# A change to a kernel

A Trainium2 kernel in Tile for eight cores. Each change is traced through the code before it is run; then its result is given, and at the end why.

## The inputs

From the reference program:

~~~python
kernel_name = 'mk_prb_d1_jaxref_r4_faa65b'
~~~

The reference program's inputs, by name, type and shape, before any split over the cores:

~~~text
L0_attn_x: bfloat16 [16, 512, 256]
L0_attn_Wq: bfloat16 [512, 256]
L0_attn_Wkv_down: bfloat16 [64, 256]
L0_attn_Wk_up: bfloat16 [512, 64]
L0_attn_Wv_up: bfloat16 [512, 64]
L0_attn_Wo: bfloat16 [256, 512]
L0_ffn_w_gate: bfloat16 [704, 256]
L0_ffn_w_up: bfloat16 [704, 256]
L0_ffn_w_down: bfloat16 [256, 704]
~~~

## The kernel

This version passes the check below.

~~~python
import concourse.bass as bass
from concourse import mybir
from concourse.kernels.custom_comms.mesh import tile_mesh_allgather_device
from concourse.libnrt import PhysicalAddress, get_dma_mask_from_physical, logical_to_physical_core_id
F32 = mybir.dt.float32
F16 = mybir.dt.float16
BF = mybir.dt.bfloat16
I32 = mybir.dt.int32
U16 = mybir.dt.uint16
A = mybir.AluOpType
AF = mybir.ActivationFunctionType
X = mybir.AxisListType.X
ALL = ("core_a", "core_b", "hbm")
GROUPS = [list(range(8))]
NT = 8
NH = 16
LEAD = 2
ET = mybir.EngineType
MANUAL = {ET.PE, ET.DVE, ET.Activation, ET.Pool, ET.SP}
MAGIC = 1.5 * 2.0**22
NORM_ON_ACT = range(0, NH, 2)
def input_shard_spec():
    return {
        "L0_attn_x": (ALL, None, None),
        "L0_ffn_w_gate": (("core_a", "core_b"), "hbm"),
        "L0_ffn_w_up": (("core_a", "core_b"), "hbm"),
        "L0_ffn_w_down": (ALL, None),
    }
def gather_on_rank0(tc, cc, recv, out, mine):
    for arm in tc.SwitchCoreId([mybir.EngineType.Pool]):
        me = arm.logical % 8
        phys = [logical_to_physical_core_id(arm.logical - me + r, arm.node_id_4, trn_type="TRN2") for r in range(8)]
        masks = [get_dma_mask_from_physical(p, phys[0]) for p in phys]
        to = PhysicalAddress.from_phys(phys[0])
        cc.remote_dma(out[:, me], mine, remote_sem=recv, pid=to.pnc, routing_id=to.rid, dma_engine_mask=masks[me])
        if me == 0:
            cc.wait_inc(recv, sum(m.bit_count() for m in masks), acquire=[out])
def v16(ap):
    return ap.rearrange("p (b j) -> p b j", j=16)
def ajb(ap):
    return ap.rearrange("p (a j b) -> p a j b", a=4, j=16)
def bc(ap):
    return ap.rearrange("p (a b) -> p a b", a=4)[:, :, None, :].to_broadcast([128, 4, 16, 11])
def fp4_exponent(nc, y, e):
    nc.vector.tensor_scalar(e.bitcast(I32), y.bitcast(I32), 0x7F800000, None, A.bitwise_and)
    nc.vector.tensor_scalar(e, e, 1.0, MAGIC, A.max, A.mult)
def fp4_grid(nc, y, e, y3, out, scale_bc):
    nc.gpsimd.tensor_tensor(y, y, e, A.add)
    nc.gpsimd.tensor_tensor(y, y, e, A.subtract)
    nc.gpsimd.tensor_tensor(out, y3, scale_bc, A.mult)
def kernel(tc, ins, outs):
    nc = tc.nc
    out = outs[0]
    x = ins["L0_attn_x"]
    with (
        tc.sbuf_pool(name="const", bufs=1) as cp,
        tc.sbuf_pool(name="work", bufs=2) as wp,
        tc.sbuf_pool(name="pexp", bufs=3) as ep,
        tc.psum_pool(name="psA", bufs=2) as pA,
        tc.psum_pool(name="psB", bufs=3) as pB,
        tc.psum_pool(name="psC", bufs=3) as pC,
        tc.manual_schedule(engines=MANUAL),
    ):
        due, clock = [], [0]
        def later(n, f, *a):
            due.append((clock[0] + n, f, a))
        def tick():
            now = [d for d in due if d[0] <= clock[0]]
            due[:] = [d for d in due if d[0] > clock[0]]
            for _, f, a in now:
                f(*a)
            clock[0] += 1
        xb = cp.tile([128, NT, 256], BF, name="xb")
        xf = x[:, :, :].rearrange("b (t p) d -> p (b t) d", p=128)
        nc.sync.dma_start(out=xb[:, 0:2, :], in_=xf[:, 0:2, :])
        nc.scalar.dma_start(out=xb[:, 2:4, :], in_=xf[:, 2:4, :])
        wkv = cp.tile([64, 256], BF, name="wkv")
        nc.scalar.dma_start(out=wkv[:], in_=ins["L0_attn_Wkv_down"][:, :])
        wk = cp.tile([128, 4, 64], BF, name="wk")
        nc.scalar.dma_start(out=wk[:], in_=ins["L0_attn_Wk_up"][:, :].rearrange("(k p) m -> p k m", p=128))
        wq = cp.tile([128, 4, 256], BF, name="wq")
        nc.scalar.dma_start(out=wq[:], in_=ins["L0_attn_Wq"][:, :].rearrange("(k p) m -> p k m", p=128))
        for i in range(2, 4):
            nc.sync.dma_start(out=xb[:, 2 * i : 2 * i + 2, :], in_=xf[:, 2 * i : 2 * i + 2, :])
        wgu = cp.tile([88, 4, 128], BF, name="wgu")
        nc.sync.dma_start(out=wgu[:, 0:2, :], in_=ins["L0_ffn_w_gate"][:, :].rearrange("(h p) c -> p h c", p=88))
        nc.sync.dma_start(out=wgu[:, 2:4, :], in_=ins["L0_ffn_w_up"][:, :].rearrange("(h p) c -> p h c", p=88))
        wd = cp.tile([32, 704], BF, name="wd")
        nc.sync.dma_start(out=wd[:], in_=ins["L0_ffn_w_down"][:, :])
        wv = cp.tile([128, 4, 64], BF, name="wv")
        nc.sync.dma_start(out=wv[:], in_=ins["L0_attn_Wv_up"][:, :].rearrange("(k p) m -> p k m", p=128))
        wo = cp.tile([128, 2, 512], BF, name="wo")
        nc.sync.dma_start(out=wo[:], in_=ins["L0_attn_Wo"][:, :].rearrange("(k p) m -> p k m", p=128))
        warm = cp.tile([128, 512], BF, name="warm")
        nc.vector.memset(warm[:], 0.0)
        mhalf = cp.tile([128, 4], F32, name="mhalf")
        nc.vector.memset(mhalf[:], -0.5)
        idf = cp.tile([128, 128], F32, name="idf")
        nc.gpsimd.memset(idf[:], 0.0)
        nc.gpsimd.affine_select(
            out=idf[:], in_=idf[:], compare_op=A.not_equal, fill=1.0, base=0,
            pattern=[[-1, 128]], channel_multiplier=1,
        )
        idh = cp.tile([128, 128], F16, name="idh")
        idb = cp.tile([128, 128], BF, name="idb")
        dummy = cp.tile([128, 4], F32, name="dummy")
        nc.scalar.activation(dummy[:], mhalf[:], AF.Exp)
        LT = [cp.tile([128, 1024], F16, name=f"LT{i}") for i in range(2)]
        QA = [cp.tile([128, 8, 512], F16, name=f"QA{i}") for i in range(2)]
        LR = [slice(0, 64), slice(64, 128)]
        ZR = [slice(64, 128), slice(0, 64)]
        OR = [slice(64, 65), slice(0, 1)]
        for i in range(2):
            eng = (nc.vector, nc.gpsimd)[i]
            eng.memset(LT[i][ZR[i], :], 0.0)
            eng.memset(LT[i][OR[i], :], -1.0)
            for g in (0, 4):
                eng.memset(QA[i][ZR[i], g : g + 4, :], 0.0)
        Ln = cp.tile([128, NT, 65], F16, name="Ln")
        nc.gpsimd.memset(Ln[:, :, 64:65], 1.0)
        def warm_up(n):
            for _ in range(n):
                pwm = pB.tile([128, 512], F32, name="pwm", tag="B")
                nc.tensor.matmul(pwm[:], warm[:, 0:128], warm[:], start=True, stop=True)
        st = cp.tile([128, NT, 6], F32, name="st")
        mv = cp.tile([128, NT, 2], F32, name="mv")
        rstd = cp.tile([128, NT], F32, name="rstd")
        nmean = cp.tile([128, NT], F32, name="nmean")
        xn = cp.tile([128, NT, 256], F16, name="xn")
        xn32 = cp.tile([128, NT, 256], F32, name="xn32")
        xnT = cp.tile([128, 2, 1024], F16, name="xnT")
        def ln_stats(t):
            nc.vector.bn_stats(st[:, t, :], xb[:, t, :])
            nc.vector.bn_aggr(mv[:, t, :], st[:, t, :])
        def ln_rstd(hb):
            sl = slice(4 * hb, 4 * hb + 4)
            nc.vector.tensor_scalar(rstd[:, sl], mv[:, sl, 1], 1e-5, None, A.add)
            nc.gpsimd.tensor_tensor(rstd[:, sl], rstd[:, sl], mhalf[:], A.pow)
        def ln_xn(t):
            nc.vector.tensor_scalar(xn[:, t, :], xb[:, t, :], mv[:, t, 0:1], rstd[:, t : t + 1], A.subtract, A.mult)
        def ln_nmean(hb):
            sl = slice(4 * hb, 4 * hb + 4)
            nc.vector.scalar_tensor_tensor(nmean[:, sl], mv[:, sl, 0], -1.0, rstd[:, sl], A.mult, A.mult)
        def xn_transpose(hb):
            ts = range(4 * hb, 4 * hb + 4)
            for k in range(2):
                pt = pC.tile([128, 4, 128], F16, name="pt", tag="C")
                for t in ts:
                    nc.tensor.transpose(pt[:, t - 4 * hb, :], xn[:, t, k * 128 : k * 128 + 128], idh[:])
                nc.scalar.copy(xnT[:, k, hb * 512 : hb * 512 + 512], pt[:].rearrange("p a b -> p (a b)"))
        wkvT = cp.tile([128, 2, 128], F16, name="wkvT")
        Mw = cp.tile([128, 2, 4, 128], F16, name="Mw")
        def weights_qk():
            pw = pC.tile([128, 2, 64], BF, name="pw", tag="C")
            for k in range(2):
                nc.tensor.transpose(pw[:, k, :], wkv[:, k * 128 : k * 128 + 128], idb[0:64, 0:64])
            nc.scalar.copy(wkvT[:, :, 0:64], pw[:])
            nc.scalar.copy(wkvT[:, :, 64:128], pw[:])
            for par in range(2):
                pm = pA.tile([128, 2, 4, 64], F32, name="pm", tag="A")
                for mt in range(2):
                    for pr in range(4):
                        nc.tensor.matmul(
                            pm[:, mt, pr, :],
                            wq[64 * par : 64 * par + 64, pr, mt * 128 : mt * 128 + 128],
                            wk[64 * par : 64 * par + 64, pr, :],
                            start=True, stop=True,
                        )
                nc.scalar.mul(Mw[:, :, :, 64 * par : 64 * par + 64], pm[:], 0.125)
        def latents(b):
            tk = slice(b * 512, b * 512 + 512)
            pl = pA.tile([128, 512], F32, name="pl", tag="A")
            for k in range(2):
                nc.tensor.matmul(pl[:], wkvT[:, k, :], xnT[:, k, tk], start=(k == 0), stop=(k == 1))
            nc.vector.tensor_copy(LT[0][0:64, tk], pl[0:64, :])
            nc.scalar.copy(LT[1][64:128, tk], pl[64:128, :])
        def latents_n(b):
            pn = pA.tile([128, 4, 64], F32, name="pn", tag="A")
            for t in range(4):
                for k in range(2):
                    nc.tensor.matmul(
                        pn[:, t, :], xnT[:, k, (4 * b + t) * 128 : (4 * b + t + 1) * 128], wkvT[:, k, 0:64],
                        start=(k == 0), stop=(k == 1),
                    )
            nc.scalar.copy(Ln[:, 4 * b : 4 * b + 4, 0:64], pn[:])
        def queries(g):
            b, pr = divmod(g, 4)
            pq = pC.tile([128, 512], F32, name="pq", tag="C")
            for k in range(2):
                nc.tensor.matmul(
                    pq[:], Mw[:, k, pr, :], xnT[:, k, b * 512 : b * 512 + 512], start=(k == 0), stop=(k == 1)
                )
            nc.scalar.copy(QA[0][0:64, g, :], pq[0:64, :])
            nc.scalar.copy(QA[1][64:128, g, :], pq[64:128, :])
        wguq = cp.tile([88, 4, 128], F16, name="wguq")
        wdq = cp.tile([32, 704], F16, name="wdq")
        wsend = cp.tile([128, 544], F16, name="wsend")
        wall = cp.tile([128, 8, 544], F16, name="wall")
        nc.gpsimd.memset(wsend[64:128, 512:544], 0.0)
        wspec = {
            "gu": (88, 32, wgu[:].rearrange("p a b -> p (a b)")),
            "d": (32, 44, wd[:]),
        }
        wst = {}
        for tag, (P, NB, _) in wspec.items():
            F = NB * 16
            wst[tag] = [
                cp.tile([P, n], F32, name=f"w{i}_{tag}") for i, n in enumerate((NB, NB, F, F))
            ]
        def wq_scale(tag):
            P, NB, w = wspec[tag]
            am = wst[tag][0]
            nc.vector.tensor_reduce(am[:], v16(w), X, A.max, apply_absolute_value=True)
        def wq_inv(tag):
            am, iv, _, _ = wst[tag]
            nc.vector.tensor_scalar(am[:], am[:], 1.0 / 6.0, 1e-12, A.mult, A.max)
            nc.vector.reciprocal(iv[:], am[:])
        def wq_ratio(tag):
            P, NB, w = wspec[tag]
            am, iv, y, _ = wst[tag]
            nc.vector.tensor_scalar(iv[:], iv[:], 1.0 - 2.0**-22, None, A.mult)
            nc.gpsimd.tensor_tensor(v16(y[:]), v16(w), iv[:, :, None].to_broadcast([P, NB, 16]), A.mult)
        def wq_grid(tag):
            am, _, y, e = wst[tag]
            fp4_exponent(nc, y[:], e[:])
            if tag == "gu":
                fp4_grid(
                    nc, y[:], e[:], v16(y[:]), v16(wguq[:].rearrange("p a b -> p (a b)")),
                    am[:, :, None].to_broadcast([88, 32, 16]),
                )
            else:
                fp4_grid(
                    nc, y[:], e[:], y[:].rearrange("p (a b j) -> p a b j", a=4, j=16),
                    wdq[:].rearrange("p (a j b) -> p a b j", a=4, j=16),
                    am[:].rearrange("p (a b) -> p a b", a=4)[:, :, :, None].to_broadcast([32, 4, 11, 16]),
                )
        def send_gu():
            pg = pC.tile([128, 4, 88], F16, name="pg", tag="C")
            for i in range(4):
                nc.tensor.transpose(pg[:, i, :], wguq[:, i, :], idh[0:88, 0:88])
            nc.vector.tensor_copy(
                wsend[:, 0:352].rearrange("p (m j b) -> p m j b", m=2, j=16),
                pg[:].rearrange("p a b -> p (a b)").rearrange("p (m b j) -> p m j b", m=2, j=16),
            )
        def send_d():
            pd = pC.tile([128, 6, 32], F16, name="pd", tag="C")
            for c in range(6):
                n = 128 if c < 5 else 64
                nc.tensor.transpose(pd[0:n, c, :], wdq[:, c * 128 : c * 128 + n], idh[0:32, 0:32])
            ds = wsend[:, 352:544].rearrange("p (c o) -> p c o", c=6)
            nc.vector.tensor_copy(ds[:, 0:5, :], pd[:, 0:5, :])
            nc.vector.tensor_copy(ds[0:64, 5, :], pd[0:64, 5, :])
            later(1, send_all)
        def send_all():
            tile_mesh_allgather_device(tc, wall[:], wsend[:], "R p f -> S p R f", replica_groups=GROUPS)
        wak = wall[:].rearrange("p (a k) n -> p a k n", k=2)
        def w_up(m, k, hf):
            return wak[:, 2 * hf : 2 * hf + 2, k, 176 * m : 176 * m + 176]
        def w_down(c):
            return wall[:, :, 352 + 32 * c : 384 + 32 * c]
        woT = cp.tile([128, 4, 256], BF, name="woT")
        BT = cp.tile([128, 4, 256], F16, name="BT")
        def weights_vo(step):
            if step == 0:
                pwo = pC.tile([128, 4, 256], BF, name="pwo", tag="C")
                for dt_ in range(4):
                    for ot in range(2):
                        nc.tensor.transpose(
                            pwo[:, dt_, ot * 128 : ot * 128 + 128], wo[:, ot, dt_ * 128 : dt_ * 128 + 128], idb[:]
                        )
                nc.scalar.copy(woT[:], pwo[:])
                return
            half = step - 1
            pb = pC.tile([128, 2, 256], F32, name="pb", tag="C")
            for par in range(2):
                ps = slice(64 * par, 64 * par + 64)
                for i in range(2):
                    pr = 2 * half + i
                    nc.tensor.matmul(pb[ps, i, :], wv[ps, pr, :], woT[ps, pr, :], start=True, stop=True)
            nc.scalar.copy(BT[:, 2 * half : 2 * half + 2, :], pb[:])
        xq = cp.tile([128, NT, 256], F16, name="xq")
        xqT = cp.tile([128, 2, 1024], F16, name="xqT")
        def normal_x(t2):
            for t in (t2, t2 + 1):
                nc.scalar.activation(
                    xn32[:, t, :], xb[:, t, :], AF.Identity, bias=nmean[:, t : t + 1], scale=rstd[:, t : t + 1]
                )
        fl = "p t (b j) -> p (t b) j"
        def quant_x(t2):
            d3 = xn32[:, t2 : t2 + 2, :].rearrange(fl, j=16)
            am = wp.tile([128, 32], F32, name="am_x")
            nc.vector.tensor_reduce(am[:], d3, X, A.max, apply_absolute_value=True)
            later(1, quant_x1, t2, d3, am)
        def quant_x1(t2, d3, am):
            nc.vector.tensor_scalar(am[:], am[:], 1.0 / 6.0, 1e-12, A.mult, A.max)
            later(1, quant_x2, t2, d3, am)
        def quant_x2(t2, d3, am):
            iv = wp.tile([128, 32], F32, name="iv_x")
            nc.vector.reciprocal(iv[:], am[:])
            y = wp.tile([128, 512], F32, name="y_x")
            nc.gpsimd.tensor_tensor(v16(y[:]), d3, iv[:, :, None].to_broadcast([128, 32, 16]), A.mult)
            later(3, quant_x3, t2, am, y)
        def quant_x3(t2, am, y):
            e = wp.tile([128, 512], F32, name="e_x")
            fp4_exponent(nc, y[:], e[:])
            fp4_grid(
                nc, y[:], e[:], v16(y[:]), xq[:, t2 : t2 + 2, :].rearrange(fl, j=16),
                am[:, :, None].to_broadcast([128, 32, 16]),
            )
            later(6, xq_transpose, t2)
        def xq_transpose(t2):
            px = pC.tile([128, 2, 2, 128], F16, name="px", tag="C")
            for i in range(2):
                for k in range(2):
                    nc.tensor.transpose(px[:, k, i, :], xq[:, t2 + i, k * 128 : k * 128 + 128], idh[:])
            nc.scalar.copy(xqT[:, :, t2 * 128 : t2 * 128 + 256], px[:].rearrange("p k t c -> p k (t c)"))
        On = cp.tile([128, NT, 512], F16, name="On")
        OT = cp.tile([128, 4, 1024], F16, name="OT")
        mcs, PTs, pos_ = {}, {}, {}
        def head(h):
            g, par = divmod(h, 2)
            return g, par, g // 4, g % 4
        def s_max(h, qt):
            g, par, b, pr = head(h)
            if par == 0 and qt == 0:
                mcs[g] = wp.tile([128, 2, 4], F16, name="mc", bufs=3)
            ps = pB.tile([128, 512], F32, name="ps", tag="B")
            nc.tensor.matmul(
                ps[:], QA[par][:, g, qt:512:4], LT[par][:, b * 512 : b * 512 + 512], start=True, stop=True
            )
            return g, par, qt, ps
        def s_max_reduce(g, par, qt, ps):
            nc.vector.tensor_reduce(mcs[g][:, par, qt : qt + 1], ps[:], X, A.max)
            if qt == 3:
                nc.sync.dma_start(out=QA[par][OR[par], g, :], in_=mcs[g][:, par, :])
        def scores(h, kt):
            g, par, b, pr = head(h)
            if kt == 0:
                PTs[h] = ep.tile([128, 4, 512], F16, name="PT")
            sT = pA.tile([128, 512], F32, name="sT", tag="A")
            ks = slice((4 * b + kt) * 128, (4 * b + kt) * 128 + 128)
            nc.tensor.matmul(sT[:], LT[par][:, ks], QA[par][:, g, :], start=True, stop=True)
            nc.scalar.activation(PTs[h][:, kt, :], sT[:], AF.Exp)
        def av(h, qt):
            g, par, b, pr = head(h)
            if qt == 0:
                pos_[h] = pC.tile([128, 4, 65], F32, name="po", tag="C")
            for kt in range(4):
                nc.tensor.matmul(
                    pos_[h][:, qt, :], PTs[h][:, kt, qt * 128 : qt * 128 + 128], Ln[:, 4 * b + kt, :],
                    start=(kt == 0), stop=(kt == 3),
                )
            if qt == 3:
                rl = wp.tile([128, 4], F32, name="rl")
                nc.vector.reciprocal(rl[:], pos_[h][:, :, 64])
                later(1, norm, h, rl)
        def norm(h, rl):
            g, par, b, pr = head(h)
            po = pos_[h]
            hh = 2 * pr + par
            if h in NORM_ON_ACT:
                for q in range(4):
                    nc.scalar.mul(On[:, 4 * b + q, hh * 64 : hh * 64 + 64], po[:, q, 0:64], rl[:, q : q + 1])
            else:
                nc.vector.tensor_tensor(
                    On[:, 4 * b : 4 * b + 4, hh * 64 : hh * 64 + 64], po[:, :, 0:64],
                    rl[:, :, None].to_broadcast([128, 4, 64]), A.mult,
                )
            if h % 2 == 1:
                later(2, o_transpose, h // 2)
        def o_transpose(g):
            b, pr = divmod(g, 4)
            pot = pC.tile([128, 4, 128], F16, name="pot", tag="C")
            for qt in range(4):
                nc.tensor.transpose(pot[:, qt, :], On[:, 4 * b + qt, pr * 128 : pr * 128 + 128], idh[:])
            nc.scalar.copy(OT[:, pr, b * 512 : b * 512 + 512], pot[:].rearrange("p a b -> p (a b)"))
        def scores2(s, i):
            qh, h = s // 8, 8 + s % 8
            g, par, b, pr = head(h)
            if i == 0:
                PTs[NH + s] = ep.tile([128, 4, 256], F16, name="PT2")
            pool, tag = (pA, "A") if s < 6 or i == 0 else (pB, "B")
            sT = pool.tile([128, 2, 256], F32, name="sT2", tag=tag)
            for k in range(2):
                ks = slice((4 + 2 * i + k) * 128, (4 + 2 * i + k) * 128 + 128)
                nc.tensor.matmul(
                    sT[:, k, :], LT[par][:, ks], QA[par][:, g, 256 * qh : 256 * qh + 256], start=True, stop=True
                )
            nc.scalar.activation(PTs[NH + s][:, 2 * i : 2 * i + 2, :], sT[:], AF.Exp)
        def av2(s, i):
            qh, hh_ = s // 8, s % 8
            if i == 0:
                pos_[NH + s] = pC.tile([128, 2, 65], F32, name="po2", tag="C")
            po = pos_[NH + s]
            for kt in range(4):
                nc.tensor.matmul(
                    po[:, i, :], PTs[NH + s][:, kt, i * 128 : i * 128 + 128], Ln[:, 4 + kt, :],
                    start=(kt == 0), stop=(kt == 3),
                )
            if i == 1:
                rl = wp.tile([128, 2], F32, name="rl2")
                nc.vector.reciprocal(rl[:], po[:, :, 64])
                later(1, norm2, s, rl)
        def norm2(s, rl):
            qh, hh_ = s // 8, s % 8
            po = pos_[NH + s]
            t0 = 4 + 2 * qh
            if s % 2 == 0:
                for q in range(2):
                    nc.scalar.mul(On[:, t0 + q, hh_ * 64 : hh_ * 64 + 64], po[:, q, 0:64], rl[:, q : q + 1])
            else:
                nc.vector.tensor_tensor(
                    On[:, t0 : t0 + 2, hh_ * 64 : hh_ * 64 + 64], po[:, :, 0:64],
                    rl[:, :, None].to_broadcast([128, 2, 64]), A.mult,
                )
                later(2, o_transpose2, s % 8 // 2, qh)
        def o_transpose2(pr, qh):
            t0 = 4 + 2 * qh
            pot = pC.tile([128, 2, 128], F16, name="pot2", tag="C")
            for q in range(2):
                nc.tensor.transpose(pot[:, q, :], On[:, t0 + q, pr * 128 : pr * 128 + 128], idh[:])
            nc.scalar.copy(OT[:, pr, t0 * 128 : t0 * 128 + 256], pot[:].rearrange("p a b -> p (a b)"))
        hh = cp.tile([128, NT, 704], F16, name="hh")
        mine = cp.tile([128, NT, 256], BF, name="mine")
        acc = cp.tile([128, 2, 256], F32, name="acc")
        hqT_s = {}
        hq_s = [cp.tile([128, 768], BF, name=f"hq{i}") for i in range(3)]
        for i in range(3):
            nc.gpsimd.memset(hq_s[i][:, 704:768], 0.0)
        def ffn_up(t, hf):
            pgu = []
            for m, pool, tag in ((0, pA, "A"), (1, pC, "C")):
                p2 = pool.tile([128, 2, 176], F32, name="p2" + tag, tag=tag)
                for k in range(2):
                    nc.tensor.matmul(
                        p2[:], xqT[:, k, t * 128 : t * 128 + 128], w_up(m, k, hf), start=(k == 0), stop=(k == 1)
                    )
                pgu.append(p2)
            sg = wp.tile([128, 2, 176], F32, name="sg", bufs=3)
            nc.scalar.activation(sg[:], pgu[0][:], AF.Silu)
            later(1, ffn_h, t, hf, sg, pgu)
        def ffn_h(t, hf, sg, pgu):
            nc.vector.scalar_tensor_tensor(
                hh[:, t, 352 * hf : 352 * hf + 352].rearrange("p (a n) -> p a n", a=2),
                sg[:], 2.0**-7, pgu[1][:], A.mult, A.mult,
            )
        def ffn_quant(t):
            hm = wp.tile([128, 44], F32, name="hm", bufs=3)
            nc.vector.tensor_reduce(
                hm[:], hh[:, t, :].rearrange("p (a j b) -> p a b j", a=4, j=16), X, A.max, apply_absolute_value=True
            )
            later(1, ffn_quant1, t, hm)
        def ffn_quant1(t, hm):
            nc.vector.tensor_scalar(hm[:], hm[:], 2.0**21 / 6.0, 1e-12 * 2.0**14, A.mult, A.max)
            hi = wp.tile([128, 44], F32, name="hi", bufs=3)
            nc.vector.reciprocal(hi[:], hm[:])
            later(1, ffn_quant2, t, hm, hi)
        def ffn_quant2(t, hm, hi):
            hi16 = wp.tile([128, 44], F16, name="hi16", bufs=3)
            nc.vector.tensor_scalar(hi16[:], hi[:], 128.0, 60000.0, A.mult, A.min)
            yh = wp.tile([128, 704], F16, name="yh", bufs=3)
            nc.vector.tensor_tensor(ajb(yh[:]), ajb(hh[:, t, :]), bc(hi16[:]), A.mult)
            later(1, ffn_quant3, t, hm, yh)
        def ffn_quant3(t, hm, yh):
            yu = yh[:].bitcast(U16)
            nc.vector.tensor_scalar(yu, yu, 255, None, A.add)
            nc.vector.tensor_scalar(yu, yu, 0xFE00, None, A.bitwise_and)
            nc.gpsimd.tensor_tensor(ajb(hq_s[t % 3][:, 0:704]), ajb(yh[:]), bc(hm[:]), A.mult)
        def hq_transpose(t):
            pht = pC.tile([128, 6, 128], BF, name="pht", tag="C")
            for c in range(6):
                nc.tensor.transpose(pht[:, c, :], hq_s[t % 3][:, c * 128 : c * 128 + 128], idb[:])
            hqT = wp.tile([128, 6, 128], BF, name="hqT")
            if t < 5:
                nc.scalar.copy(hqT[:], pht[:])
            else:
                nc.vector.tensor_copy(hqT[:], pht[:])
            hqT_s[t] = hqT
        def ffn_down(t, prs):
            hqT = hqT_s.pop(t)
            pf = pC.tile([128, 256], F32, name="pf", tag="C")
            nc.tensor.matmul(pf[:], idb[:], xb[:, t, :], start=True, stop=False)
            for pr in prs:
                nc.tensor.matmul(pf[:], OT[:, pr, t * 128 : t * 128 + 128], BT[:, pr, :], start=False, stop=False)
            pf3 = pf[:].rearrange("p (r o) -> p r o", r=8)
            for c in range(6):
                nc.tensor.matmul(pf3, hqT[:, c, :], w_down(c), start=False, stop=(c == 5))
            if len(prs) == 4:
                nc.scalar.copy(mine[:, t, :], pf[:])
            else:
                nc.scalar.copy(acc[:, t - 6, :], pf[:])
        def attn_out(t, prs):
            pf = pC.tile([128, 256], F32, name="pf2", tag="C")
            for pr in prs:
                nc.tensor.matmul(
                    pf[:], OT[:, pr, t * 128 : t * 128 + 128], BT[:, pr, :], start=(pr == prs[0]), stop=(pr == prs[-1])
                )
            nc.vector.tensor_tensor(mine[:, t, :], pf[:], acc[:, t - 6, :], A.add)
        of = out[:, :, :].rearrange("(r b) (t p) d -> p r b t d", r=8, p=128)
        CH = ((0, 2), (2, 2), (4, 2), (6, 1), (7, 1))
        evs = {t0: cp.tile([128, 8, n, 256], BF, name=f"every{t0}") for t0, n in CH}
        def clear_out():
            for e in evs.values():
                nc.gpsimd.memset(e[:].bitcast(F32), 0.0)
        def send_out(i):
            t0, n = CH[i]
            gather_on_rank0(tc, cc, cc.sems[i], evs[t0][:], mine[:, t0 : t0 + n, :])
            if t0 < 6:
                later(6, store_out, i)
            else:
                store_out(i)
        def store_out(i):
            t0, n = CH[i]
            for t in range(n):
                nc.sync.dma_start(out=of[:, :, t0 // 4, t0 % 4 + t, :], in_=evs[t0][:, :, t, :])
        maxes = [(h, qt) for h in range(NH) for qt in range(4)]
        pend = []
        def next_max(n=1):
            for _ in range(n):
                if maxes:
                    pend.append(s_max(*maxes.pop(0)))
        def reduce_max(n=2):
            for _ in range(n):
                if pend:
                    s_max_reduce(*pend.pop(0))
        warm_up(12)
        nc.vector.tensor_copy(idb[:], idf[:])
        nc.vector.tensor_copy(idh[:], idf[:])
        weights_qk()
        warm_up(4)
        for t in range(4):
            ln_stats(t)
        ln_rstd(0)
        for t in range(4):
            ln_xn(t)
        xn_transpose(0)
        latents(0)
        queries(0)
        next_max(3)
        ln_stats(4)
        queries(1)
        reduce_max(1)
        next_max(1)
        latents_n(0)
        reduce_max(1)
        next_max(1)
        reduce_max(1)
        next_max(1)
        reduce_max(1)
        next_max(1)
        for t in range(5, 8):
            later(t - 5, ln_stats, t)
        later(3, ln_rstd, 1)
        later(0, wq_scale, "gu")
        later(1, wq_inv, "gu")
        later(2, wq_ratio, "gu")
        later(1, wq_scale, "d")
        later(2, wq_inv, "d")
        later(3, wq_ratio, "d")
        later(6, wq_grid, "gu")
        later(8, wq_grid, "d")
        for t in range(4, 8):
            later(5 + (t - 4) // 2, ln_xn, t)
        later(7, ln_nmean, 0)
        later(7, ln_nmean, 1)
        later(0, queries, 2)
        later(4, queries, 3)
        later(8, xn_transpose, 1)
        later(11, latents, 1)
        later(12, latents_n, 1)
        for n in range(4):
            later(13 + 4 * n, queries, 4 + n)
            later((8, 12, 16, 20)[n], normal_x, 2 * n)
            later((10, 14, 18, 22)[n], quant_x, 2 * n)
        later(13, send_gu)
        later(16, send_d)
        for n in range(3):
            later((22, 24, 26)[n], weights_vo, n)
        for h in range(8):
            for i in range(4):
                scores(h, i)
                reduce_max()
                if i == 3:
                    for qt in range(4):
                        later(2 + qt, av, h, qt)
                tick()
                next_max()
        later(4, clear_out)
        for t in range(NT):
            for hf in range(2):
                ffn_up(t, hf)
                reduce_max()
                tick()
                if (2 * t + hf) % 4 != 3:
                    next_max()
        base = clock[0]
        with tc.collective(replica_groups=GROUPS, shared_outs=[e[:] for e in evs.values()], sems=len(CH)) as cc:
            for t in range(NT):
                q = max(1, 3 * t - 2)
                later(q, ffn_quant, t)
                later(q + 7, hq_transpose, t)
                d = (10, 12, 15, 18, 23, 24, 27, 31)[t]
                later(d, ffn_down, t, range((4, 4, 4, 4, 4, 4, 1, 2)[t]))
                if t in (1, 3, 5):
                    later(max(d + 1, 17), send_out, t // 2)
            for s in range(16):
                for i in range(2):
                    scores2(s, i)
                    reduce_max()
                    if i == 1:
                        for q in range(2):
                            later(2 + q, av2, s, q)
                    tick()
                    next_max()
            while due:
                tick()
            for t in (6, 7):
                attn_out(t, range(1 if t == 6 else 2, 4))
                send_out(t - 3)
~~~

## The check

Each version is built for the chip and then run in the instruction-level simulator with its race detector on. The run must end, and the outputs must be finite and agree with the reference within bounds. A version can fail by a data race, a semaphore race, a deadlock, NaN or inf, wrong values, a read of memory that it has not written, or a refusal by the build. The simulator fills memory that was never written with NaN and refuses most reads of bytes that still belong to an earlier tile. Tile gives a tile its slot at its first write; tiles of one tag take their slots in the order in which the code first writes them, while other ready work may be reordered; a deadlock over slots is found when the kernel is built. The race detector takes semaphore waits and drains, with what follows from them, as order. Queue order serves between TensorE's matmuls and transposes, except in the row-tile case below; on another engine it does not order a compute instruction's write after an earlier compute instruction's read, whatever the distance. It also counts as data races, when nothing orders them, two engines on one PSUM bank and 32-partition quadrant, reads included; two matmuls from different row tiles of one tiling mode into one bank and quadrant; and two Pool instructions in which different Q7 cores both read or both write the same 16 partitions, the cores being counted from each operand's start partition. A wait on an engine's compute instruction covers its earlier compute instructions. Most reads of SBUF or PSUM bytes last written under another tensor's name are refused, padding included.

## Change 1, to the kernel above

~~~diff
--- before.py
+++ after.py
@@ -14,7 +14,7 @@
 GROUPS = [list(range(8))]
 NT = 8
 NH = 16
-LEAD = 2
+P1 = 4
 ET = mybir.EngineType
 MANUAL = {ET.PE, ET.DVE, ET.Activation, ET.Pool, ET.SP}
 MAGIC = 1.5 * 2.0**22
@@ -470,7 +470,7 @@
             pht = pC.tile([128, 6, 128], BF, name="pht", tag="C")
             for c in range(6):
                 nc.tensor.transpose(pht[:, c, :], hq_s[t % 3][:, c * 128 : c * 128 + 128], idb[:])
-            hqT = wp.tile([128, 6, 128], BF, name="hqT")
+            hqT = wp.tile([128, 6, 128], BF, name="hqT", bufs=4)
             if t < 5:
                 nc.scalar.copy(hqT[:], pht[:])
             else:
@@ -531,52 +531,51 @@
         for t in range(4):
             ln_stats(t)
         ln_rstd(0)
+        wq_scale("gu")
         for t in range(4):
             ln_xn(t)
         xn_transpose(0)
+        wq_inv("gu")
+        wq_scale("d")
+        wq_ratio("gu")
+        wq_inv("d")
+        wq_ratio("d")
         latents(0)
         queries(0)
         next_max(3)
-        ln_stats(4)
+        ln_nmean(0)
+        reduce_max(1)
         queries(1)
-        reduce_max(1)
         next_max(1)
         latents_n(0)
         reduce_max(1)
         next_max(1)
+        normal_x(0)
         reduce_max(1)
         next_max(1)
         reduce_max(1)
         next_max(1)
-        for t in range(5, 8):
-            later(t - 5, ln_stats, t)
-        later(3, ln_rstd, 1)
-        later(0, wq_scale, "gu")
-        later(1, wq_inv, "gu")
-        later(2, wq_ratio, "gu")
-        later(1, wq_scale, "d")
-        later(2, wq_inv, "d")
-        later(3, wq_ratio, "d")
-        later(6, wq_grid, "gu")
-        later(8, wq_grid, "d")
-        for t in range(4, 8):
-            later(5 + (t - 4) // 2, ln_xn, t)
-        later(7, ln_nmean, 0)
-        later(7, ln_nmean, 1)
+        later(0, wq_grid, "gu")
+        later(1, wq_grid, "d")
         later(0, queries, 2)
         later(4, queries, 3)
-        later(8, xn_transpose, 1)
+        for t in range(4, 8):
+            later(t - 3, ln_stats, t)
+        later(5, ln_rstd, 1)
+        later(8, ln_nmean, 1)
+        for t in range(4, 8):
+            later(6 + (t - 4) // 2, ln_xn, t)
+        later(9, xn_transpose, 1)
         later(11, latents, 1)
         later(12, latents_n, 1)
+        later(14, queries, 4)
+        later(8, send_gu)
+        later(11, send_d)
         for n in range(4):
-            later(13 + 4 * n, queries, 4 + n)
-            later((8, 12, 16, 20)[n], normal_x, 2 * n)
-            later((10, 14, 18, 22)[n], quant_x, 2 * n)
-        later(13, send_gu)
-        later(16, send_d)
-        for n in range(3):
-            later((22, 24, 26)[n], weights_vo, n)
-        for h in range(8):
+            if n:
+                later((0, 3, 9, 12)[n], normal_x, 2 * n)
+            later((2, 5, 10, 13)[n], quant_x, 2 * n)
+        for h in range(P1):
             for i in range(4):
                 scores(h, i)
                 reduce_max()
@@ -593,16 +592,28 @@
                 tick()
                 if (2 * t + hf) % 4 != 3:
                     next_max()
-        base = clock[0]
+        for n in range(1, 4):
+            later((1, 4, 8, 12)[n], queries, 4 + n)
+        for n in range(3):
+            later((16, 18, 20)[n], weights_vo, n)
         with tc.collective(replica_groups=GROUPS, shared_outs=[e[:] for e in evs.values()], sems=len(CH)) as cc:
             for t in range(NT):
-                q = max(1, 3 * t - 2)
+                q = (1, 6, 11, 16, 20, 24, 28, 32)[t]
                 later(q, ffn_quant, t)
                 later(q + 7, hq_transpose, t)
-                d = (10, 12, 15, 18, 23, 24, 27, 31)[t]
+                d = (25, 27, 29, 31, 38, 39, 42, 46)[t]
                 later(d, ffn_down, t, range((4, 4, 4, 4, 4, 4, 1, 2)[t]))
                 if t in (1, 3, 5):
-                    later(max(d + 1, 17), send_out, t // 2)
+                    later(d + 1, send_out, t // 2)
+            for h in range(P1, 8):
+                for i in range(4):
+                    scores(h, i)
+                    reduce_max()
+                    if i == 3:
+                        for qt in range(4):
+                            later(2 + qt, av, h, qt)
+                    tick()
+                    next_max()
             for s in range(16):
                 for i in range(2):
                     scores2(s, i)
~~~

### Trace

1. The diff, in order.
 - `LEAD = 2` becomes `P1 = 4`.
 - `hqT` in `wp` goes from two buffers to four.
 - `wq_scale`, `wq_inv` and `wq_ratio` move before the loops, as do `ln_nmean(0)` and `normal_x(0)`. `ln_stats(4)` moves into the loop.
 - The offsets of `wq_grid`, `ln_*`, `xn_transpose`, `send_*`, `normal_x` and `quant_x` change. Of `queries(4..7)`, only `queries(4)` stays in the first phase, at 14.
 - The first head loop runs heads 0 to 3, which is 16 ticks.
 - `base` goes. `queries(5..7)` and `weights_vo` are placed at 4, 8, 12 and 16, 18, 20 after the ffn_up loop.
 - Tables `q` and `d` change, and heads 4 to 7 run inside the collective before `scores2`.

2. Names: `LEAD` and `base` have no other use in the printed code. `P1` is module level, defined before use.

3. Space: `hqT` is 6·128·2 = 1536 bytes, so growth is 3072 bytes per partition. The const tiles come to about 161,120 bytes (`evs` 32,768, `QA` 16,384, `hh` 11,264 among them). `work` is about 24,960 and `pexp` 18,432. The total is about 204,512 against 224 KiB less the 16 KiB of scratch, which is 212,992 in the Trainium skill's SBUF page. About 8 KiB remain.

4. Weights: `wq_scale("gu")` needs only the DMA of `wgu`. Per tag the order stays scale, inv, ratio, then `wq_grid` at 0 and 1. `send_gu` at 8 and `send_d` at 11 follow, and `send_all` comes at 12. `wsend` is full by then: columns 0:352, 352:544, and the memset of `wsend[64:128, 512:544]`. The first `ffn_up` is emitted at clock 16, so `wall` is written before its read.

5. Second batch of the layer norm: `ln_stats` 4..7 at 1..4, `ln_rstd(1)` at 5, `ln_xn` at 6, 6, 7, 7, `ln_nmean(1)` at 8, `xn_transpose(1)` at 9, `latents(1)` at 11, `latents_n(1)` at 12, `queries(4)` at 14. `normal_x` for tiles 4 and 6 is at 9 and 12, after `nmean`. Each reader follows its writer.

6. Is `xqT` ready for `ffn_up`? The chain takes 1 + 1 + 3 + 6 = 11 ticks after `quant_x` at 2, 5, 10, 13, so transposes land at 13, 16, 21, 24. `ffn_up(t, 0)` is emitted at clock 16 + 2t: t=0 at 16, t=2 at 20, t=4 at 24, t=6 at 28. All are later. `normal_x` precedes each `quant_x` (before the loop, then 3<5, 9<10, 12<13). `am_x`, with two buffers, lives 2–7, 5–10, 10–15, 13–18. The third tile takes the slot freed at 7, the fourth that freed at 10.

7. Maxima: 7 `s_max` calls precede the loop and 4 are reduced, which completes head 0 before `scores(0, 0)`. The peak of `pend` is 3, equal to the three "B" slots. The first phase issues 16 more and the ffn_up loop 12, giving 35. Indices 32 to 34 are head 8, which needs `queries(4)` (14) and `latents(1)` (11). In the collective, index 35+j follows tick j. Head 10 is index 40, after tick 5, with `queries(5)` at 4. Head 12 is index 48, after tick 13, with `queries(6)` at 8. Head 14 is index 56, after tick 21, with `queries(7)` at 12. Index 63 follows tick 28 and is reduced at clock 29. `scores2(7, 0)` reads that head at clock 30. The margin is one tick, yet the order is right.

8. Does `ffn_down` read `OT` too early? `scores(7, 3)` is at collective clock 15, `av` at 17..20, `norm` at 21, `o_transpose(3)` at 23. `weights_vo` ends at 20. `ffn_down(0)` is at 25. For the second batch, `scores2(7, 1)` is at 31, `av2` at 33, 34, `norm2` 35, `o_transpose2` 37, and `ffn_down(4)` is at 38. For tile 6, pair 0 of the second half ends with s=9: clock 35, then transpose at 41, against 42. For tile 7, s=11: clock 39, transpose at 45, against 46. The remaining pairs are drained by `while due` before `attn_out`.

9. `hqT` and `hq_s`: `hq_transpose` runs at 8, 13, 18, 23, 27, 31, 35, 39, and `ffn_down` at 25, 27, 29, 31, 38, 39, 42, 46. At 23 four are live. Tile 4 at 27 takes the slot freed at 25; tile 5 at 31 that freed at 27; tiles 6 and 7 those of 29 and 31. Two buffers would have locked the queue, four do not. `hq_s[t % 3]` is rewritten for tile 3 at 19, while tile 0 was read at 8. Later pairs are spaced alike.

10. Slots of tag "C", three of them. Can TensorE wait for a slot whose release needs a later TensorE instruction? At tick 17 `p2C` of clock 16, `p2C` of clock 17 and `po` of head 2 hold all three when `av(3, 0)` asks. `ffn_h` comes later in the tick but on VectorE, reading finished matmuls and `sg`. Nothing ahead of it on that queue needs `av(3, 0)`. Tick 21 is alike: `px` waits on `ffn_h` or `norm(3)`, both VectorE. The request resolves.

11. The join of `av` and `av2`: at tick 19 `po` of head 7 and `po2` of s=0 both still await TensorE writes, leaving one slot. At 20 `weights_vo(2)` uses it and a ScalarE copy frees it, then `av(7, 3)` and `av2(0, 1)` finish both tiles. At 21 `av2(1, 0)` takes the third slot. At 23 `pht`, `po2` and `pot` come while `po2` of s=1 awaits `norm2`; `pht` is released by a copy already emitted. No cycle arises.

12. Tags "A", "PT", "PT2": `sT` is freed by its own exp. `PT` lives from 4h to 4h+8, so three overlap, matching `bufs=3`. `PT2` lives from 2s to 2s+4, also three.

13. Sends: `send_out` at 28, 32, 40, after `ffn_down(1)`, `(3)`, `(5)` at 27, 31, 39, using semaphores 0 to 2. The tail uses 3 and 4. `clear_out`, at tick 20, is emitted before the collective opens. Rank 0's wait stalls only its own Pool queue after its own send, and no other rank awaits anything that rank 0 does behind that wait.

14. Pool and PSUM sharing: moved Pool operations keep operands starting at partition 0, so cores map alike. `pb` still writes its two row tiles to different quadrants. Readers of one bank on two engines are serialised by Tile's bank tracking.

15. No fault was found. The riskiest access is `ffn_down(4)` reading `OT` of pair 3 at 38, closed by `later(2, o_transpose2, s % 8 // 2, qh)` landing at 37. Next is the `hqT` rotation, closed by `bufs=4`. The forecast is a pass, with the residual risk in slot interplay.

Verdict before the run: it passes the check (chance of passing: 83 in 100).

### Result

The version passed the check.

## Why change 1 passed

A near version read memory that it had not written, or went out of bounds:

~~~text
concourse.bass_interp.WorkerFailure: Worker process crashed during simulation: 1 (exit code 1), 2 (exit code 1), 3 (exit code 1), 4 (exit code 1), 5 (exit code 1), 6 (exit code 1), 7 (exit code 1), 8 (exit code 1)
Worker 1 raised RuntimeError: Attempt to read data for sbuf tensor QA0_149 (id: 22) accessed memory that's partially uninitialized
(The other workers' errors are in this exception's `raised`, and on stderr.)
~~~

From that version to this one:

~~~diff
--- before.py
+++ after.py
@@ -564,4 +564,10 @@
         later(5, ln_rstd, 1)
         later(8, ln_nmean, 1)
+        for t in range(4, 8):
+            later(6 + (t - 4) // 2, ln_xn, t)
+        later(9, xn_transpose, 1)
+        later(11, latents, 1)
+        later(12, latents_n, 1)
+        later(14, queries, 4)
         later(8, send_gu)
         later(11, send_d)
@@ -587,11 +593,6 @@
                 if (2 * t + hf) % 4 != 3:
                     next_max()
-        for t in range(4, 8):
-            later((t - 4) // 2, ln_xn, t)
-        later(2, xn_transpose, 1)
-        later(4, latents, 1)
-        later(5, latents_n, 1)
-        for n in range(4):
-            later((5, 7, 10, 13)[n], queries, 4 + n)
+        for n in range(1, 4):
+            later((1, 4, 8, 12)[n], queries, 4 + n)
         for n in range(3):
             later((16, 18, 20)[n], weights_vo, n)
~~~

The easiest place to break is the maxima queue running into the second batch. Before the loops 7 `s_max` calls are issued; the four-head loop adds 16 and the `ffn_up` loop 12, so indices 0 to 34 go out before the collective. Indices 32 to 34 are head 8, which `head` maps to `QA[0]`, g=4. `s_max` reads all 128 partitions of `QA[par][:, g, qt:512:4]`, and rows 0:64 are written only by `queries(4)`; the memset covers `ZR`.

Index 32 is issued after tick 28. `later(14, queries, 4)`, with `later(11, latents, 1)` for `LT`, puts the writers ahead.

The near version had `later(2, xn_transpose, 1)`, `later(4, latents, 1)` and `later((5, 7, 10, 13)[n], queries, 4 + n)` after the `ffn_up` loop. So `queries(4)` was emitted after all three reads, and the run stopped on `QA0_149`, "partially uninitialized": the zeroed half was written, the query half was not. The message names the tensor; that head 8's `s_max` was the reader is likely, by the count. The deciding rule is the check's refusal to read unwritten memory; the order comes from the code.

On a chip. No chip run of this version is shown, and a pass in the simulator leaves that open.

The trace in hindsight. The forecast was right. Step 7 decided it: "Indices 32 to 34 are head 8, which needs `queries(4)` (14) and `latents(1)` (11)". Recounting gives the same 35 issued maxima, and index 63 is reduced at 29 against `scores2(7, 0)` at 30. The byte sum of step 3 (204,512) and the clocks of steps 6, 8 and 9 also recount.

Step 13 is false at "Rank 0's wait stalls only its own Pool queue": `cc.wait_inc(recv, ..., acquire=[out])` by default executes nothing and holds no engine; this core's later reads and writes of that `evs` buffer wait for the count.

The pass settles, for the simulator, the doubts over the "C" slots in steps 10 and 11 and over the four `hqT` buffers.

To carry over. When a change delays the producers of a second batch, count how far an independent work list (here `maxes`, drained by `next_max`) has run by then, and check that the first item touching that batch is emitted after its writer.
